# A change to a kernel

A Trainium2 kernel in Tile for eight cores. Each change is traced through the code before it is run; then its result is given, and at the end why.

## The inputs

From the reference program:

~~~python
kernel_name = 'mk_adj_resnorm_d1_adj_64_1c9e1d'
_drawn_inputs = setup_float32
def setup_float32(seed: int = 0):
    np.random.seed(seed)
    _w = jnp.asarray
    def _rec_inputs():
        import jax
        import jax.numpy as jnp
        _gk = jax.random.key(0)
        x = -0.0001071 + 1.001 * jax.random.normal(jax.random.fold_in(_gk, 1), (8, 3000, 64), jnp.float32)
        _w = (1.0 + jnp.arange(3000, dtype=jnp.float32)) ** -0.5
        _w = _w / _w.mean()
        _pij = jnp.clip(0.00133333 * _w[:, None] * _w[None, :], 0.0, 1.0)
        _a = jax.random.uniform(jax.random.fold_in(_gk, 2), (8, 3000, 3000)) < _pij
        _af = _a.astype(jnp.float32)
        adj = _af
        return x, adj
    x, adj = _rec_inputs()
    def _L0_gnn_setup():
        import jax, jax.numpy as jnp
        import numpy as np
        B, N, F = (2, 3000, 64)
        H, OUT, ATT = (4, 16, 16)
        DENSITY = 0.01
        key = jax.random.key(0)
        ks = jax.random.split(key, 6)
        h = jax.random.normal(ks[0], (B, N, F), dtype=jnp.float32)
        a = (jax.random.uniform(ks[1], (B, N, N)) < DENSITY).astype(jnp.float32)
        glorot = lambda k, shape: jax.random.uniform(k, shape, jnp.float32, -1.0, 1.0) * jnp.sqrt(6.0 / (shape[-2] + shape[-1]))
        kernel = glorot(ks[2], (H, F, OUT))
        attention_kernel = glorot(ks[3], (H, F, ATT))
        attention_kernel_2 = glorot(ks[4], (H, F, ATT))
        bias = jax.random.normal(ks[5], (1, 1, H, OUT), dtype=jnp.float32) * 0.01
        return {'h': h, 'a': a, 'kernel': kernel, 'attention_kernel': attention_kernel, 'attention_kernel_2': attention_kernel_2, 'bias': bias}
    _L0_gnn_all = _L0_gnn_setup()
    _L0_gnn_in = {k: v for k, v in _L0_gnn_all.items() if k in ('kernel', 'attention_kernel', 'attention_kernel_2', 'bias', )}
    del _L0_gnn_all
    return {
        "x": x,
        "adj": adj,
        "L0_gnn_kernel": _L0_gnn_in["kernel"],
        "L0_gnn_attention_kernel": _L0_gnn_in["attention_kernel"],
        "L0_gnn_attention_kernel_2": _L0_gnn_in["attention_kernel_2"],
        "L0_gnn_bias": _L0_gnn_in["bias"],
    }
def setup_float32(seed=0):
    import zlib
    import numpy as np
    out = dict(_drawn_inputs(seed))
    spreads = {}
    factors = {'L0_gnn_bias': 8.0}
    for name, (base, spread) in spreads.items():
        noise = np.random.default_rng([zlib.crc32(name.encode()), seed]).standard_normal(out[name].shape)
        drawn = base * np.exp(spread * noise) if base else spread * noise
        out[name] = jnp.asarray(drawn.astype(out[name].dtype))
    for name, factor in factors.items():
        out[name] = (out[name] * factor).astype(out[name].dtype)
    return out
def setup_inputs():
    return {k: jnp.asarray(v).astype(jnp.bfloat16) for k, v in setup_float32(0).items()}
~~~

## The kernel

This version passes the check below.

~~~python
from concourse import mybir
import concourse.bass as bass
BF = mybir.dt.bfloat16
F32 = mybir.dt.float32
I32 = mybir.dt.int32
ACT = mybir.ActivationFunctionType
OP = mybir.AluOpType
AX = mybir.AxisListType
N = 3000
NA = 24
PR = 125
BIG = 1024.0
RUNS = [(1, 3), (2, 2), (3, 2), (4, 4), (6, 3), (8, 41)]
WIDTHS = [8 * w for w, n in RUNS for _ in range(n)]
STARTS = [sum(WIDTHS[:i]) for i in range(len(WIDTHS))]
NS = len(WIDTHS)
PAGES = [(0, 8), (0, 8)] + [(STARTS[i], WIDTHS[i]) for i in range(1, NS)]
NP = len(PAGES)
N1 = 12
N32 = 26
SSTART = []
_s = 0
SUBS = []
for _i, (_c, _w) in enumerate(PAGES):
    SSTART.append(_s)
    for _k in range(1 if _i < N1 else 2):
        SUBS.append((_c + 32 * _k, min(32, _w - 32 * _k)))
        _s += 1
NSS = len(SUBS)
HUB = next(i for i, (c, w) in enumerate(SUBS) if c == 376)
VBLOCKS = [(0, 7), (7, 14), (14, HUB)] + [(j, min(NSS, j + 7)) for j in range(HUB, NSS, 7)]
assert HUB == 18
GBLOCKS = [(0, N1), (12, 28), (28, 44), (44, 60), (60, 80), (80, NSS)]
BATCHES = [(0, 8), (8, 12), (12, 20), (20, 26), (26, 36), (36, 46), (46, 56)]
def input_shard_spec():
    A = ("core_a", "core_b", "hbm")
    return {"x": (A, None, None), "adj": (A, None, None)}
def load_w(nc, t, w, eng):
    eng.dma_start(t, w.rearrange("h f o -> f h o"))
def layer_norm_tail(nc, pool, eps, num, xa, biasb, outt, na, tag):
    y = pool.tile([PR, na, 64], F32, name=tag + "y")
    nc.gpsimd.tensor_tensor(y[:], num, biasb.unsqueeze(1).to_broadcast([PR, na, 64]), op=OP.add)
    nc.scalar.activation(y[:], y[:], ACT.Relu)
    nc.gpsimd.tensor_tensor(y[:], y[:], xa, op=OP.add)
    s = pool.tile([PR, na], F32, name=tag + "s")
    nc.vector.tensor_reduce(s[:], y[:], axis=AX.X, op=OP.add)
    nc.vector.tensor_scalar(s[:], s[:], 1.0 / 64, None, op0=OP.mult)
    nc.gpsimd.tensor_tensor(y[:], y[:], s[:].unsqueeze(2).to_broadcast([PR, na, 64]), op=OP.subtract)
    sq = pool.tile([PR, na, 64], F32, name=tag + "q")
    nc.scalar.activation(sq[:], y[:], ACT.Square)
    v = pool.tile([PR, na], F32, name=tag + "v")
    nc.vector.tensor_reduce(v[:], sq[:], axis=AX.X, op=OP.add)
    nc.scalar.activation(v[:], v[:], ACT.Ln, bias=eps, scale=1.0 / 64)
    nc.scalar.activation(v[:], v[:], ACT.Exp, scale=-0.5)
    nc.gpsimd.tensor_tensor(outt, y[:], v[:].unsqueeze(2).to_broadcast([PR, na, 64]), op=OP.mult)
def dense_all(tc, ins, consts, mine):
    nc = tc.nc
    x, adj = ins["x"], ins["adj"]
    idb, biasb, eps = consts
    adjv = adj[0].rearrange("(p a) m -> a p m", a=24)
    with tc.sbuf_pool(name="dp", bufs=1) as dp:
        x_sb = dp.tile([PR, NA, 64], BF, name="dx")
        nc.sync.dma_start(x_sb[:], x[0].rearrange("(p a) f -> p a f", a=24))
        wq = dp.tile([64, 4, 32], BF, name="dwq")
        wk = dp.tile([64, 4, 32], BF, name="dwk")
        wv = dp.tile([64, 4, 16], BF, name="dwv")
        nc.vector.memset(wq[:], 0.0)
        nc.vector.memset(wk[:], 0.0)
        load_w(nc, wq[:, :, 0:16], ins["L0_gnn_attention_kernel"], nc.sync)
        load_w(nc, wk[:, :, 0:16], ins["L0_gnn_attention_kernel_2"], nc.sync)
        load_w(nc, wv[:], ins["L0_gnn_kernel"], nc.sync)
        xT = dp.tile([64, 24, 125], BF, name="dxT")
        QT = dp.tile([128, 24, 125], BF, name="dQT")
        KT = dp.tile([128, 3000], BF, name="dKT")
        KTv = KT[:].rearrange("k (p a) -> k a p", a=24)
        V = dp.tile([PR, 24, 64], BF, name="dV")
        with tc.psum_pool(name="dps0", bufs=1) as pp:
            for a in range(0, 24, 4):
                tp = pp.tile([64, 4, 128], BF, name="dxtp")
                for k in range(4):
                    nc.tensor.transpose(tp[:, k, 0:125], x_sb[:, a + k, :], idb[0:125, 0:125])
                nc.vector.tensor_copy(xT[:, a:a + 4, :], tp[:, :, 0:125])
                q = pp.tile([128, 4, 125], F32, name="dq")
                nc.tensor.matmul(q[:], lhsT=wq[:].rearrange("f h o -> f (h o)"), rhs=xT[:, a:a + 4, :], start=True, stop=True)
                nc.vector.tensor_copy(QT[:, a:a + 4, :], q[:])
                kk = pp.tile([128, 4, 125], F32, name="dkk")
                nc.tensor.matmul(kk[:], lhsT=wk[:].rearrange("f h o -> f (h o)"), rhs=xT[:, a:a + 4, :], start=True, stop=True)
                nc.vector.tensor_copy(KTv[:, a:a + 4, :], kk[:])
                v = pp.tile([PR, 4, 64], F32, name="dv")
                for k in range(4):
                    nc.tensor.matmul(v[:, k, :], lhsT=xT[:, a + k, :], rhs=wv[:].rearrange("f h o -> f (h o)"), start=True, stop=True)
                nc.vector.tensor_copy(V[:, a:a + 4, :], v[:])
        with tc.psum_pool(name="dps", bufs=1) as pp, tc.For_i(0, 24, 1) as a:
            at = dp.tile([PR, N], BF, name="dat")
            nc.sync.dma_start(at[:], adjv[bass.ds(a, 1)].rearrange("a p m -> (a p) m"))
            qt = dp.tile([128, PR], BF, name="dqt")
            nc.vector.tensor_copy(qt[:], QT[:, bass.ds(a, 1), :].rearrange("k a p -> k (a p)"))
            xa = dp.tile([PR, 1, 64], BF, name="dxa")
            nc.vector.tensor_copy(xa[:], x_sb[:, bass.ds(a, 1), :])
            neg = dp.tile([PR, N], F32, name="dneg")
            nc.vector.tensor_scalar(neg[:], at[:], 0.0, -1e9, op0=OP.is_equal, op1=OP.mult)
            nz = dp.tile([PR, N], BF, name="dnz")
            nc.vector.tensor_scalar(nz[:], at[:], 0.0, None, op0=OP.not_equal)
            o = dp.tile([PR, 1, 64], F32, name="do")
            for h in range(4):
                t = dp.tile([PR, N], F32, name="dt")
                for j in range(6):
                    s = pp.tile([PR, 512], F32, name="ds", bufs=2)
                    nc.tensor.matmul(s[:, 0:500], lhsT=qt[32 * h:32 * h + 32, :],
                                     rhs=KT[32 * h:32 * h + 32, 500 * j:500 * j + 500], start=True, stop=True)
                    nc.vector.tensor_tensor(t[:, 500 * j:500 * j + 500], s[:, 0:500],
                                            at[:, 500 * j:500 * j + 500], op=OP.mult)
                nc.vector.scalar_tensor_tensor(t[:], t[:], 0.2, t[:], op0=OP.mult, op1=OP.max)
                nc.vector.scalar_tensor_tensor(t[:], t[:], 0.25, neg[:], op0=OP.mult, op1=OP.add)
                nmx = dp.tile([PR, 1], F32, name="dnmx")
                nc.vector.tensor_reduce(nmx[:], t[:], axis=AX.X, op=OP.max)
                nc.vector.tensor_scalar(nmx[:], nmx[:], -1.0, None, op0=OP.mult)
                den = dp.tile([PR, 1], F32, name="dden")
                nc.scalar.activation(t[:], t[:], ACT.Exp, bias=nmx[:], accum_out=den[:])
                p = dp.tile([PR, N], BF, name="dpp")
                nc.vector.tensor_tensor(p[:], t[:], nz[:], op=OP.mult)
                pt = dp.tile([PR, 24, 125], BF, name="dpt")
                pv = p[:].rearrange("p (q c) -> p c q", c=24)
                for c in range(0, 24, 4):
                    tp = pp.tile([PR, 4, 128], BF, name="dtp", bufs=2)
                    for k in range(4):
                        nc.tensor.transpose(tp[:, k, 0:125], pv[:, c + k, :], idb[0:125, 0:125])
                    nc.vector.tensor_copy(pt[:, c:c + 4, :], tp[:, :, 0:125])
                num = pp.tile([PR, 16], F32, name="dnum")
                for c in range(24):
                    nc.tensor.matmul(num[:], lhsT=pt[:, c, :], rhs=V[:, c, 16 * h:16 * h + 16],
                                     start=(c == 0), stop=(c == 23))
                nc.vector.reciprocal(den[:], den[:])
                nc.vector.tensor_scalar(o[:, 0, 16 * h:16 * h + 16], num[:], den[:], None, op0=OP.mult)
            res = dp.tile([PR, 1, 64], BF, name="dres")
            layer_norm_tail(nc, dp, eps, o[:], xa[:], biasb, res[:], 1, "dl")
            nc.vector.tensor_copy(mine[:, bass.ds(a, 1), :], res[:])
FORCE_DENSE = False
FOLD = ("pe", "dve", "pe", "dve")
def kernel(tc, ins, outs):
    nc = tc.nc
    out = outs[0]
    nc.scalar.preload_act_table_set("natural_log_exp_and_others")
    with tc.sbuf_pool(name="keep", bufs=1) as keep:
        mine = keep.tile([PR, NA, 64], BF, name="mine")
        flag = keep.tile([1, 1], I32, name="flag")
        idb = keep.tile([128, 128], BF, name="idb")
        biasb = keep.tile([PR, 64], BF, name="biasb")
        eps = keep.tile([PR, 1], F32, name="eps")
        with tc.sbuf_pool(name="main", bufs=1) as pool:
            sparse(tc, ins, out, pool, mine, flag, idb, biasb, eps)
        fl = nc.values_load(flag[0:1, 0:1], min_val=0, max_val=1)
        with tc.If(fl > 0):
            dense_all(tc, ins, (idb, biasb[:], eps[:]), mine)
            with tc.sbuf_pool(name="ex", bufs=1) as ex:
                every = ex.tile([PR, 8, 1536], BF, name="every")
                with tc.collective(replica_groups=[list(range(8))], shared_outs=[every[:]], sems=1) as cc:
                    (recv,) = cc.sems
                    cc.remote_dma_broadcast_einops(every[:], mine[:].rearrange("p a f -> p (a f)"), remote_sem=recv,
                                                   repeat="R p f -> S p R f")
                    cc.wait_inc(recv, 16, acquire=[every[:]])
                nc.sync.dma_start(out.rearrange("r (p a) f -> p r (a f)", a=24), every[:])
def send_out(tc, out, mine, got, gs, extra=None):
    nc = tc.nc
    ev = [t[:, 0:2048].rearrange("p (r f) -> p r f", r=8) for t in got]
    shared = ev + ([extra[0]] if extra else [])
    with tc.collective(replica_groups=[list(range(8))], shared_outs=shared, sems=1) as cc:
        (recv,) = cc.sems
        n = 0
        for e, g in zip(ev, gs):
            n += cc.remote_dma_broadcast_einops(e, mine[:, 4 * g:4 * g + 4, :].rearrange("p a f -> p (a f)"), remote_sem=recv,
                                                repeat="R p f -> S p R f")
        if extra:
            n += cc.remote_dma_broadcast_einops(extra[0], extra[1], remote_sem=recv, repeat="R p f -> S p R f")
        cc.wait_inc(recv, n, acquire=shared)
    ov = out.rearrange("r (p a) f -> p r a f", a=24)
    for e, g in zip(ev, gs):
        nc.sync.dma_start(ov[:, :, 4 * g:4 * g + 4, :], e.rearrange("p r (a f) -> p r a f", a=4))
def sparse(tc, ins, out, pool, mine, flag, idb, biasb, eps):
    nc = tc.nc
    x, adj = ins["x"], ins["adj"]
    adjv = adj[0].rearrange("(p a) m -> a p m", a=24)
    x_sb = pool.tile([PR, NA, 64], BF, name="x_sb")
    nc.sync.dma_start(x_sb[:], x[0].rearrange("(p a) f -> p a f", a=24))
    wqk = pool.tile([64, 2, 64], BF, name="wqk")
    wv = pool.tile([64, 64], BF, name="wv")
    for i, k in enumerate(("L0_gnn_attention_kernel", "L0_gnn_attention_kernel_2")):
        load_w(nc, wqk[:, i, :].rearrange("f (h o) -> f h o", h=4), ins[k], nc.sync)
    load_w(nc, wv[:].rearrange("f (h o) -> f h o", h=4), ins["L0_gnn_kernel"], nc.sync)
    nc.sync.dma_start(biasb[:], ins["L0_gnn_bias"].rearrange("a b h o -> (a b) (h o)").to_broadcast([PR, 64]))
    nc.gpsimd.memset(idb[:], 0.0)
    nc.gpsimd.affine_select(out=idb[:], in_=idb[:], compare_op=OP.not_equal, fill=1.0, base=0,
                            pattern=[[-1, 128]], channel_multiplier=1)
    nc.gpsimd.memset(eps[:], 1e-5)
    hm2 = pool.tile([128, 2, 4], F32, name="hm2")
    nc.gpsimd.memset(hm2[:], 0.25)
    nc.gpsimd.affine_select(out=hm2[:], in_=hm2[:], compare_op=OP.is_ge, fill=0.0, base=0, pattern=[[-64, 2], [-16, 4]], channel_multiplier=1)
    nc.gpsimd.affine_select(out=hm2[:], in_=hm2[:], compare_op=OP.is_ge, fill=0.0, base=15, pattern=[[64, 2], [16, 4]], channel_multiplier=-1)
    hm = pool.tile([128, 4], F32, name="hm")
    nc.gpsimd.tensor_tensor(hm[:], hm2[:, 0], hm2[:, 1], op=OP.add)
    gm = pool.tile([128, 2, 4, 32], BF, name="gm")
    nc.gpsimd.memset(gm[:], 0.0)
    for base in (0, -64):
        nc.gpsimd.affine_select(out=gm[:], in_=gm[:], compare_op=OP.not_equal, fill=BIG, base=base,
                                pattern=[[-32, 2], [0, 4], [-1, 32]], channel_multiplier=1)
    tri = pool.tile([PR, 128], BF, name="tri")
    nc.gpsimd.memset(tri[:], 1.0)
    nc.gpsimd.affine_select(out=tri[:], in_=tri[:], compare_op=OP.is_ge, fill=0.0, base=0,
                            pattern=[[1, 128]], channel_multiplier=-1)
    iotaE = pool.tile([PR, 32, 2], BF, name="iotaE")
    nc.gpsimd.iota(iotaE[:], pattern=[[1, 32], [0, 2]], base=1, channel_multiplier=0, allow_small_or_imprecise_dtypes=True)
    iotaP = pool.tile([128, 128, 2], BF, name="iotaP")
    nc.gpsimd.iota(iotaP[:], pattern=[[1, 128], [0, 2]], base=1, channel_multiplier=0, allow_small_or_imprecise_dtypes=True)
    pidx = pool.tile([PR, 1], BF, name="pidx")
    nc.gpsimd.iota(pidx[:], pattern=[[0, 1]], base=1, channel_multiplier=1, allow_small_or_imprecise_dtypes=True)
    qmv = pool.tile([128, 2], F32, name="qmv")
    nc.gpsimd.memset(qmv[:], 0.0)
    nc.gpsimd.memset(qmv[64:128, 0:1], -1.0)
    nc.gpsimd.memset(qmv[0:64, 1:2], -1.0)
    QK = pool.tile([PR, NA, 2, 64], BF, name="QK")
    GW = pool.tile([128, NSS, 4, 32], BF, name="GW")
    VB = pool.tile([128, NSS, 68], BF, name="VB")
    hv = pool.tile([128, 4, 16], BF, name="hv")
    nc.gpsimd.memset(hv[:], 1.0)
    nc.gpsimd.affine_select(out=hv[:], in_=hv[:], compare_op=OP.is_ge, fill=0.0, base=0, pattern=[[-32, 4], [0, 16]], channel_multiplier=1)
    nc.gpsimd.affine_select(out=hv[:], in_=hv[:], compare_op=OP.is_ge, fill=0.0, base=31, pattern=[[32, 4], [0, 16]], channel_multiplier=-1)
    RBs = [pool.tile([PR, (NP - N32) // 2, 4, 32, 2], BF, name=f"RB{i}") for i in range(2)]
    P24 = [pool.tile([128, 10, 4, 32], BF, name=f"P24_{i}") for i in range(3)]
    for t in RBs:
        nc.gpsimd.memset(t[:].rearrange("p q k e s -> p (q k) e s")[:, :, 24:32, :], 0.0)
    for t in P24:
        nc.gpsimd.memset(t[:].rearrange("p q k e -> p (q k) e")[:, :, 24:32], 0.0)
    for b, (i0, i1) in enumerate(VBLOCKS):
        if i0 >= HUB and b % 2:
            nc.gpsimd.memset(VB[:, i0:i1, 0:64], 0.0)
    hvh = pool.tile([128, HUB, 4, 16], BF, name="hvh")
    for i in range(HUB):
        w = SUBS[i][1]
        nc.gpsimd.affine_select(out=hvh[:, i], in_=hv[:], compare_op=OP.is_ge, fill=0.0, base=w - 1,
                                pattern=[[32, 4], [0, 16]], channel_multiplier=-1)
    nc.gpsimd.tensor_copy(VB[:, 0:HUB, 64:68], hvh[:, :, :, 0])
    nc.gpsimd.tensor_copy(VB[:, HUB:NSS, 64:68], hv[:, :, 0].unsqueeze(1).to_broadcast([128, NSS - HUB, 4]))
    with tc.sbuf_pool(name="work", bufs=1) as wk, tc.psum_pool(name="ps", bufs=1) as pp:
        xTt = wk.tile([128, NP, 68], BF, name="Osb", bufs=2)
        xT = xTt[:].rearrange("p a f -> p (a f)")[0:64, 0:N]
        xTv = xT.rearrange("k (p a) -> k a p", a=24)
        KTt = wk.tile([128, NP // 2, 128, 2], BF, name="RT")
        KT = KTt[:].rearrange("p a b c -> p (a b c)")[:, 0:NSS * 32].rearrange("p (s i) -> p s i", i=32)
        wkf = wk.tile([64, 2, 64], BF, name="wkf")
        nc.vector.tensor_copy(wkf[:], wqk[:, 1:2, :].to_broadcast([64, 2, 64]))
        for g in range(6):
            a = 4 * g
            tp = pp.tile([128, 4, 256], BF, name="misc", bufs=2)
            for k in range(4):
                nc.tensor.transpose(tp[0:64, k, 0:125], x_sb[:, a + k, :], idb[0:125, 0:125])
            xc = wk.tile([64, 4, 128], BF, name="xc", bufs=2)
            nc.scalar.copy(xc[:, :, 0:125], tp[0:64, :, 0:125])
            nc.vector.tensor_copy(xTv[:, a:a + 4, :], tp[0:64, :, 0:125])
            qkt = pp.tile([128, 512], F32, name="gp", bufs=2)
            qk = qkt[0:PR].rearrange("p (k t m) -> p k t m", k=4, t=2)
            for k in range(4):
                nc.tensor.matmul(qk[:, k], lhsT=xc[:, k, 0:125], rhs=wqk[:], start=True, stop=True)
            nc.scalar.copy(QK[:, a:a + 4], qk)
        def key_table():
            for i0 in range(0, NSS, 16):
                i1 = min(NSS, i0 + 16)
                ktt = pp.tile([128, 512], F32, name="gp", bufs=2)
                kt = ktt[:].rearrange("p (s i) -> p s i", i=32)
                for i in range(i0, i1):
                    if i < HUB:
                        nc.tensor.matmul(kt[:, i - i0, :], lhsT=wkf[:].rearrange("f t o -> f (t o)"), rhs=xT[:, SUBS[i][0]:SUBS[i][0] + 32], start=True, stop=True)
                j0 = max(i0, HUB)
                if j0 < i1:
                    nc.tensor.matmul(kt[:, j0 - i0:i1 - i0, :], lhsT=wkf[:].rearrange("f t o -> f (t o)"), rhs=xT[:, SUBS[j0][0]:SUBS[j0][0] + 32 * (i1 - j0)], start=True, stop=True)
                nc.scalar.copy(KT[:, i0:i1, :], kt[:, 0:i1 - i0, :])
        def score_weights(b):
            i0, i1 = GBLOCKS[b]
            for u in range(2):
                r, mr = (slice(0, 64), slice(64, 128)) if u == 0 else (slice(64, 128), slice(0, 64))
                if b == 0:
                    gw = GW[:, i0:i1].rearrange("p (s u) h i -> p s u h i", u=2)[:, :, u]
                    kt = KT[r, i0:i1].rearrange("p (s u) i -> p s u i", u=2)[:, :, u]
                    for h in range(4):
                        if u == 0:
                            nc.vector.tensor_scalar(gw[r, :, h, :], kt, hm[r, h:h + 1], None, op0=OP.mult)
                        else:
                            nc.scalar.mul(gw[r, :, h, :], kt, hm[r, h:h + 1])
                    nc.gpsimd.tensor_copy(gw[mr].rearrange("p s h i -> p s (h i)"),
                                          gm[mr, 0].rearrange("p h i -> p (h i)").unsqueeze(1).to_broadcast([64, (i1 - i0) // 2, 128]))
                else:
                    gw = GW[:, i0:i1].rearrange("p (s u t) h i -> p s u t h i", u=2, t=2)[:, :, u]
                    kt = KT[r, i0:i1].rearrange("p (s u t) i -> p s u t i", u=2, t=2)[:, :, u]
                    for h in range(4):
                        if u == 0:
                            nc.vector.tensor_scalar(gw[r, :, :, h, :], kt, hm[r, h:h + 1], None, op0=OP.mult)
                        else:
                            nc.scalar.mul(gw[r, :, :, h, :], kt, hm[r, h:h + 1])
                    nc.gpsimd.tensor_copy(gw[mr].rearrange("p s t h i -> p s (t h i)"),
                                          gm[mr].rearrange("p t h i -> p (t h i)").unsqueeze(1).to_broadcast([64, (i1 - i0) // 4, 256]))
        def value_weights(b):
            i0, i1 = VBLOCKS[b]
            vpt = pp.tile([128, 512], F32, name="acc", bufs=2)
            vp = vpt[:].rearrange("p (s f) -> p s f", f=64)
            for i in range(i0, i1):
                c = SUBS[i][0]
                for h in range(4):
                    nc.tensor.matmul(vp[32 * h:32 * h + 32, i - i0, :], lhsT=xT[:, c:c + 32], rhs=wv[:], start=True, stop=True,
                                     tile_position=(0, 32 * h))
            if i0 < HUB:
                nc.vector.tensor_tensor(VB[:, i0:i1, 0:64], vp[:, 0:i1 - i0, :], hvh[:, i0:i1].rearrange("p s h o -> p s (h o)"), op=OP.mult)
            elif b % 2 == 0:
                nc.vector.tensor_tensor(VB[:, i0:i1, 0:64], vp[:, 0:i1 - i0, :],
                                        hv[:].rearrange("p h o -> p (h o)").unsqueeze(1).to_broadcast([128, i1 - i0, 64]), op=OP.mult)
            else:
                for h in range(4):
                    nc.scalar.copy(VB[32 * h:32 * h + 32, i0:i1, 16 * h:16 * h + 16], vp[32 * h:32 * h + 32, 0:i1 - i0, 16 * h:16 * h + 16])
        groups(tc, out, pool, wk, pp, mine, flag, idb, biasb, eps, x_sb, adjv, tri, iotaE, iotaP, pidx, qmv, QK, GW, VB, RBs, P24,
               key_table, score_weights, value_weights)
def groups(tc, out, pool, wk, pp, mine, flag, idb, biasb, eps, x_sb, adjv, tri, iotaE, iotaP, pidx, qmv, QK, GW, VB, RBs, P24,
           key_table, score_weights, value_weights):
    nc = tc.nc
    na = N32 // 2
    nb = NP // 2 - na
    rmax = wk.tile([PR, NP // 2, 4, 2], BF, name="rmax")
    st = [dict() for _ in range(6)]
    cnts = [0]
    def fold(g, k):
        S = st[g]
        if k == 0:
            S["at"] = []
            S["cnt"] = wk.tile([PR, 4, 375], BF, name="cnt")
        at = pool.tile([PR, N], BF, name="at", bufs=9)
        S["at"].append(at)
        nc.sync.dma_start(at[:], adjv[4 * g + k])
        if g:
            return
        how = FOLD[k]
        if how == "pe":
            fo = pp.tile([128, 512], F32, name="misc", bufs=2)
            for j in range(8):
                nc.tensor.matmul(fo[:, 0:375], lhsT=idb[0:PR, :], rhs=at[:, j:N:8], start=(j == 0), stop=(j == 7))
            nc.scalar.copy(S["cnt"][:, k, :], fo[0:PR, 0:375])
        else:
            eng = nc.vector if how == "dve" else nc.gpsimd
            ft = wk.tile([PR, na, 4, 32, 2], BF, name="RA", bufs=2)
            f = ft[:].rearrange("p q k e s -> p (q k e s)")[:, 0:1500].rearrange("p (u w) -> p u w", w=4)
            av = at[:].rearrange("p (u w) -> p u w", w=8)
            eng.tensor_tensor(f, av[:, :, 0:4], av[:, :, 4:8], op=OP.add)
            eng.tensor_tensor(f[:, :, 0:2], f[:, :, 0:2], f[:, :, 2:4], op=OP.add)
            eng.tensor_tensor(S["cnt"][:, k, :], f[:, :, 0], f[:, :, 1], op=OP.add)
    def piece(g, m):
        S = st[g]
        k, part = divmod(m, 3)
        if part == 0:
            fold(g, k)
        at, cnt, o = S["at"][k], S["cnt"], 125 * part
        fo = pp.tile([128, 512], F32, name="misc", bufs=2)
        for j in range(8):
            nc.tensor.matmul(fo[:, 0:125], lhsT=idb[0:PR, :], rhs=at[:, 8 * o + j:8 * o + 1000:8], start=(j == 0), stop=(j == 7))
        if part == 0:
            nc.scalar.copy(cnt[:, k, o:o + 125], fo[0:PR, 0:125])
        else:
            nc.vector.tensor_copy(cnt[:, k, o:o + 125], fo[0:PR, 0:125])
        if part == 2:
            strips(g, slice(k, k + 1))
    def warm(n):
        for _ in range(n):
            fo = pp.tile([128, 512], F32, name="misc", bufs=2)
            nc.tensor.matmul(fo[:], lhsT=idb[:], rhs=GW[:, 0:4].rearrange("p s h i -> p (s h i)"), start=True, stop=True)
    def strips(g, ks):
        S = st[g]
        if "c" not in S:
            S["c"] = wk.tile([PR, 4, NS], BF, name="c")
        w, n = RUNS[-1]
        eng = nc.gpsimd if g else nc.vector
        nk = ks.stop - ks.start
        src = S["cnt"][:, ks, 375 - w * n:].rearrange("p k (n w) -> p k n w", w=w)
        c4 = wk.tile([PR, nk, n, 4], BF, name="c4")
        eng.tensor_tensor(c4[:], src[:, :, :, 0:4], src[:, :, :, 4:8], op=OP.add)
        eng.tensor_tensor(c4[:, :, :, 0:2], c4[:, :, :, 0:2], c4[:, :, :, 2:4], op=OP.add)
        eng.tensor_tensor(S["c"][:, ks, NS - n:], c4[:, :, :, 0], c4[:, :, :, 1], op=OP.add)
    def rank(g):
        S = st[g]
        cnt = S["cnt"]
        if g == 0:
            strips(g, slice(0, 4))
        c = S["c"]
        s0 = u0 = 0
        for w, n in RUNS:
            src = cnt[:, :, u0:u0 + w * n].rearrange("p k (n w) -> p k n w", w=w)
            if w == 1:
                nc.vector.tensor_copy(c[:, :, s0:s0 + n], src[:, :, :, 0])
            elif w < 8:
                with nc.allow_low_precision("integers up to 64"):
                    nc.vector.tensor_reduce(c[:, :, s0:s0 + n], src, axis=AX.X, op=OP.add)
            s0 += n
            u0 += w * n
        ind = wk.tile([PR, 4, NS], BF, name="ind")
        nc.vector.tensor_scalar(ind[:], c[:], 0.0, None, op0=OP.is_gt)
        rkt = pp.tile([128, 512], F32, name="misc", bufs=2)
        rk = rkt[:, 0:4 * NS].rearrange("p (k s) -> p k s", k=4)
        nc.tensor.matmul(rk, lhsT=tri[:], rhs=ind[:], start=True, stop=True)
        rho = wk.tile([PR, NP // 2, 4, 2], BF, name="rho")
        S["rho"] = rho
        nc.vector.tensor_tensor(rho[:, 1:].rearrange("p q k s -> p k q s"),
                                rk[0:PR, :, 1:].rearrange("p k (q s) -> p k q s", s=2),
                                ind[:, :, 1:].rearrange("p k (q s) -> p k q s", s=2), op=OP.mult)
        nc.vector.tensor_tensor(rho[:, 0, :, 0], rk[0:PR, :, 0], ind[:, :, 0], op=OP.mult)
        nc.vector.tensor_scalar(rho[:, 0, :, 1], rho[:, 0, :, 0], -32.0, None, op0=OP.add)
        if g == 0:
            nc.vector.tensor_copy(rmax[:], rho[:])
        else:
            nc.vector.tensor_tensor(rmax[:], rmax[:], rho[:], op=OP.max)
    def onehot(g, part):
        S = st[g]
        if part == 0:
            S["RA"] = wk.tile([PR, na, 4, 32, 2], BF, name="RA", bufs=2)
        q0, q1 = ((0, 7), (7, 13), (13, 21), (21, 28))[part]
        t, b, e = (S["RA"], 0, 32) if part < 2 else (RBs[g % 2], na, 24)
        n = (q1 - q0) * 4
        nc.vector.tensor_tensor(
            t[:, q0 - b:q1 - b].rearrange("p q k e s -> p (q k) e s")[:, :, 0:e, :],
            iotaE[:, 0:e, :].unsqueeze(1).to_broadcast([PR, n, e, 2]),
            S["rho"][:, q0:q1].rearrange("p q k s -> p (q k) s").unsqueeze(2).to_broadcast([PR, n, e, 2]),
            op=OP.is_equal)
    def Rof(g, pg):
        return st[g]["RA"][:, pg // 2, :, :, pg % 2] if pg < N32 else RBs[g % 2][:, pg // 2 - na, :, :, pg % 2]
    def Rpar(g, p0, npr, k, e, u):
        t, q = (st[g]["RA"], p0 // 2) if p0 < N32 else (RBs[g % 2], p0 // 2 - na)
        return t[:, q:q + npr, k, 0:e, u]
    def row_index(g, p0, p1):
        S = st[g]
        if p0 == 0:
            S["ri"] = pp.tile([128, 512], F32, name="acc", bufs=2)
        ri = S["ri"]
        for pg in range(p0, p1):
            nc.tensor.matmul(ri[:, pg:pg + 1], lhsT=Rof(g, pg).rearrange("p k e -> p (k e)"), rhs=pidx[:], start=True, stop=True)
        if p1 == NP:
            rix = wk.tile([128, NP // 2, 2], BF, name="rix")
            S["rix"] = rix
            nc.vector.tensor_copy(rix[:].rearrange("p q s -> p (q s)"), ri[:, 0:NP])
            S["RT"] = wk.tile([128, NP // 2, 128, 2], BF, name="RT")
    def transposed(g, i):
        S = st[g]
        q0, q1 = 7 * i, 7 * i + 7
        nc.vector.tensor_tensor(S["RT"][:, q0:q1], iotaP[:].unsqueeze(1).to_broadcast([128, q1 - q0, 128, 2]),
                                S["rix"][:, q0:q1].unsqueeze(2).to_broadcast([128, q1 - q0, 128, 2]), op=OP.is_equal)
    def load_slots(g, p0, p1):
        S = st[g]
        ats = S["at"]
        if p0 == 0:
            S["O"] = wk.tile([128, NP, 68], BF, name="Osb", bufs=2)
        E = 32 if p0 < N32 else 24
        npr = (p1 - p0) // 2
        qm = pp.tile([128, 2, 512], F32, name="qm")
        qmv_ = [qm[:, u, 0:4 * npr * E].rearrange("p (k q e) -> p k q e", k=4, q=npr) for u in range(2)]
        lo, hi = slice(0, 64), slice(64, 128)
        for k in range(4):
            for u in range(2):
                nc.tensor.matmul(qmv_[u][hi if u else lo, k], lhsT=QK[:, 4 * g + k, 0, :], rhs=Rpar(g, p0, npr, k, E, u), start=True, stop=True)
        for q in range(npr):
            for k in range(4):
                for u in range(2):
                    c0 = PAGES[p0 + 2 * q + u][0]
                    nc.tensor.matmul(qmv_[u][lo if u else hi, k, q], lhsT=ats[k][:, c0:c0 + 64], rhs=Rof(g, p0 + 2 * q + u)[:, k, 0:E], start=True, stop=True)
        qs = wk.tile([128, 2, 512], BF, name="qs", bufs=3)
        for u in range(2):
            nc.vector.tensor_scalar(qs[:, u, 0:4 * npr * E], qm[:, u, 0:4 * npr * E], qmv[:, u:u + 1], None, op0=OP.add)
        S[("qs", p0)] = [qs[:, u, 0:4 * npr * E].rearrange("p (k q e) -> p q k e", k=4, q=npr) for u in range(2)]
    def scores(g, p0, g0, g1):
        S = st[g]
        E = 32 if p0 < N32 else 24
        E4 = 4 * E
        ns = 1 if p0 < N1 else 2
        per = 512 // E4
        qsv = S[("qs", p0)]
        nq = (g1 - g0) * ns
        es = [wk.tile([128, 1024], BF, name=n, bufs=2) for n in ("e1", "e2")]
        for b0 in range(0, nq, per):
            b1 = min(nq, b0 + per)
            gp = pp.tile([128, 512], F32, name="gp", bufs=2)
            for q in range(b0, b1):
                pr = g0 - p0 + q // ns
                nc.tensor.matmul(gp[:, (q - b0) * E4:(q - b0 + 1) * E4],
                                 lhsT=GW[:, SSTART[g0] + q].rearrange("p h i -> p (h i)"),
                                 rhs=qsv[pr % 2][:, pr // 2], start=True, stop=True)
            for e, sc in zip(es, (1.0, 0.2)):
                nc.scalar.activation(e[:, b0 * E4:b1 * E4], gp[:, 0:(b1 - b0) * E4], ACT.Exp, scale=sc)
        S[("e", g0)] = es
    def values(g, p0, g0, g1):
        S = st[g]
        E = 32 if p0 < N32 else 24
        E4 = 4 * E
        ns = 1 if p0 < N1 else 2
        npg = g1 - g0
        nq = npg * ns
        e1, e2 = S[("e", g0)]
        if E == 32:
            P = wk.tile([128, 8, 4, 32], BF, name="P32", bufs=2)
        else:
            P = P24[cnts[0] % 3]
            cnts[0] += 1
        nc.vector.tensor_tensor(P[:, 0:nq].rearrange("p q k e -> p (q k) e")[:, :, 0:E],
                                e1[:, 0:nq * E4].rearrange("p (m e) -> p m e", e=E),
                                e2[:, 0:nq * E4].rearrange("p (m e) -> p m e", e=E), op=OP.max)
        for h0 in range(0, npg, 7):
            h1 = min(npg, h0 + 7)
            Ot = pp.tile([128, 512], F32, name="misc", bufs=2)
            O = Ot[:, 0:476].rearrange("p (n f) -> p n f", f=68)
            for q in range(h0 * ns, h1 * ns):
                nc.tensor.matmul(O[:, q // ns - h0, :], lhsT=P[:, q].rearrange("p k e -> p (k e)"), rhs=VB[:, SSTART[g0] + q, :],
                                 start=(q % ns == 0), stop=(q % ns == ns - 1))
            nc.scalar.copy(S["O"][:, g0 + h0:g0 + h1, :], O[:, 0:h1 - h0, :])
    def scatter(g, ks, p0, p1):
        S = st[g]
        if "num" not in S:
            S["num"] = wk.tile([PR, 4, 68], F32, name="num", bufs=2)
        if p0 == 0:
            for k in ks:
                S[("acc", k)] = pp.tile([128, 512], F32, name="acc" if k < 2 or len(ks) == 2 else "gp", bufs=2)
        for pg in range(p0, p1):
            for k in ks:
                r = slice(32 * k, 32 * k + 32)
                nc.tensor.matmul(S[("acc", k)][:, 0:68], lhsT=S["RT"][r, pg // 2, :, pg % 2], rhs=S["O"][r, pg, :],
                                 start=(pg == 0), stop=(pg == NP - 1))
        if p1 == NP:
            for k in ks:
                nc.scalar.copy(S["num"][:, k, :], S[("acc", k)][0:PR, 0:68])
    def finish(g):
        num = st[g]["num"]
        rden = wk.tile([PR, 4, 4], F32, name="rden")
        nc.vector.tensor_scalar(rden[:], num[:, :, 64:68], 1e-30, None, op0=OP.max)
        nc.vector.reciprocal(rden[:], rden[:])
        nv = num[:, :, 0:64]
        nc.gpsimd.tensor_tensor(nv.rearrange("p k (h o) -> p k h o", h=4), nv.rearrange("p k (h o) -> p k h o", h=4),
                                rden[:].unsqueeze(3).to_broadcast([PR, 4, 4, 16]), op=OP.mult)
        layer_norm_tail(nc, wk, eps[:], nv, x_sb[:, 4 * g:4 * g + 4, :], biasb[:], mine[:, 4 * g:4 * g + 4, :], 4, "ln")
    def norms(part, n2):
        a = 2 * part
        sq = wk.tile([PR, 4, 64], F32, name="lnq")
        v = QK[:, a:a + 2].rearrange("p a t f -> p (a t) f")
        nc.gpsimd.tensor_tensor(sq[:], v, v, op=OP.mult)
        nc.vector.tensor_reduce(n2[:, a:a + 2].rearrange("p a t h -> p (a t h)"), sq[:].rearrange("p a (g o) -> p (a g) o", o=16), axis=AX.X, op=OP.add)
    n2 = wk.tile([PR, NA, 2, 4], F32, name="n2")
    subs = []
    for p0, p1 in BATCHES:
        step = (8 if p0 < N32 else 10) // (1 if p0 < N1 else 2)
        subs += [(p0, p1, g0, min(g0 + step, p1)) for g0 in range(p0, p1, step)]
    assert len(subs) == 12
    stream = [(g,) + x for g in range(6) for x in subs]
    cut3 = (0, 19, 38, NP)
    cut2 = (0, 28, NP)
    def extras(g, i):
        if g < 5:
            m = (i + 4) % 12
            if i < 8:
                piece(g + 1, m)
            elif g < 4:
                piece(g + 2, m)
            else:
                warm(2)
            if i == 8:
                rank(g + 1)
            if i in (9, 10, 11):
                onehot(g + 1, i - 9)
            if g > 0:
                if i == 0:
                    onehot(g, 3)
                if i < 3:
                    row_index(g - 1, cut3[i], cut3[i + 1])
                if i in (3, 4, 5, 6):
                    transposed(g - 1, i - 3)
                if i in (8, 9):
                    scatter(g - 1, (0, 1), cut2[i - 8], cut2[i - 7])
                if i in (10, 11):
                    scatter(g - 1, (2, 3), cut2[i - 10], cut2[i - 9])
            if g > 1 and i == 0:
                finish(g - 2)
            if g == 4 and i >= 8:
                norms(i - 8, n2)
        else:
            if i < 11:
                warm(2)
            if i < 4:
                norms(4 + 2 * i, n2)
                norms(5 + 2 * i, n2)
            if i == 0:
                onehot(5, 3)
                finish(3)
                row_index(4, 0, NP)
            if i in (1, 2):
                transposed(4, 2 * i - 2)
                transposed(4, 2 * i - 1)
            if i in (2, 3):
                scatter(4, (0, 1), (0, 28)[i - 2], (28, NP)[i - 2])
            if i in (4, 5):
                scatter(4, (2, 3), (0, 28)[i - 4], (28, NP)[i - 4])
            if i == 6:
                row_index(5, 0, NP)
                finish(4)
            if i in (7, 8, 9, 10):
                transposed(5, i - 7)
            if i == 5:
                send((0, 1, 2, 3), True)
            if i == 11:
                send((4,))
    def flags():
        m3 = wk.tile([PR, 5], F32, name="m3")
        r2 = rmax[:].rearrange("p q k s -> p (q k s)")
        nc.vector.tensor_reduce(m3[:, 0:1], r2[:, 8:N32 * 4], axis=AX.X, op=OP.max)
        nc.vector.tensor_reduce(m3[:, 1:2], rmax[:, 0, :, 1], axis=AX.X, op=OP.max)
        nc.vector.tensor_reduce(m3[:, 2:3], r2[:, N32 * 4:], axis=AX.X, op=OP.max)
        for t in range(2):
            nc.vector.tensor_reduce(m3[:, 3 + t:4 + t], n2[:, :, t, :], axis=AX.XY, op=OP.max)
        m3b = wk.tile([PR, 5], BF, name="m3b")
        nc.vector.tensor_copy(m3b[:], m3[:])
        mm = wk.tile([1, 5], F32, name="mm")
        mtt = pp.tile([128, 512], F32, name="misc", bufs=2)
        for t in range(4):
            nc.tensor.matmul(mtt[0:1, t * 128:t * 128 + PR], lhsT=m3b[:, t:t + 1], rhs=idb[0:PR, 0:PR], start=True, stop=True)
        nc.vector.tensor_reduce(mm[:, 0:4], mtt[0:1].rearrange("p (t m) -> p t m", t=4)[:, :, 0:PR], axis=AX.X, op=OP.max)
        mt2 = pp.tile([128, 512], F32, name="misc", bufs=2)
        nc.tensor.matmul(mt2[0:1, 0:PR], lhsT=m3b[:, 4:5], rhs=idb[0:PR, 0:PR], start=True, stop=True)
        nc.vector.tensor_reduce(mm[:, 4:5], mt2[0:1, 0:PR], axis=AX.X, op=OP.max)
        fb = wk.tile([1, 4], F32, name="fb")
        nc.vector.tensor_scalar(fb[:, 0:2], mm[:, 0:2], 32.5, None, op0=OP.is_gt)
        nc.vector.tensor_scalar(fb[:, 2:3], mm[:, 2:3], 24.5, None, op0=OP.is_gt)
        nc.vector.tensor_tensor(fb[:, 3:4], mm[:, 3:4], mm[:, 4:5], op=OP.mult)
        nc.vector.tensor_scalar(fb[:, 3:4], fb[:, 3:4], 57600.0, None, op0=OP.is_le)
        nc.vector.tensor_scalar(fb[:, 3:4], fb[:, 3:4], -1.0, 1.0, op0=OP.mult, op1=OP.add)
        fm = wk.tile([1, 1], F32, name="fm")
        nc.vector.tensor_reduce(fm[:], fb[:], axis=AX.X, op=OP.max)
        if FORCE_DENSE:
            nc.vector.memset(fm[:], 1.0)
        ffs = wk.tile([1, 16], BF, name="ffs")
        nc.vector.tensor_copy(ffs[:], fm[:].to_broadcast([1, 16]))
        return ffs
    def send(gs, with_flags=False):
        got = [pool.tile([PR, N], BF, name="at", bufs=9) for _ in gs]
        if not with_flags:
            send_out(tc, out, mine, got, gs)
            return
        ffs = flags()
        ffa = wk.tile([1, 8, 16], BF, name="ffa")
        send_out(tc, out, mine, got, gs, (ffa[:], ffs[:]))
        fr = wk.tile([1, 1], F32, name="fr")
        nc.vector.tensor_reduce(fr[:], ffa[:], axis=AX.XY, op=OP.max)
        nc.vector.tensor_copy(flag[:], fr[:])
    for k in range(4):
        fold(0, k)
    key_table()
    score_weights(0)
    rank(0)
    for i in range(4):
        onehot(0, i)
    load_slots(0, *BATCHES[0])
    gb, vb = [1], [0]
    for m in range(4):
        piece(1, m)
    todo = [(g, p0, p1) for g in range(6) for p0, p1 in BATCHES][1:]
    for j, (g, p0, p1, g0, g1) in enumerate(stream):
        if todo and (j + 1 == len(stream) or stream[j + 1][:3] != (g, p0, p1)):
            load_slots(*todo.pop(0))
        scores(g, p0, g0, g1)
        if g == 0:
            need = SSTART[min(g1 + 5, NP - 1)]
            while gb[0] < len(GBLOCKS) and GBLOCKS[gb[0]][0] <= need:
                score_weights(gb[0])
                gb[0] += 1
            need = SSTART[g1] if g1 < NP else NSS
            while vb[0] < len(VBLOCKS) and VBLOCKS[vb[0]][0] < need:
                value_weights(vb[0])
                vb[0] += 1
        if j > 0:
            pg_, pp0, _, pg0, pg1 = stream[j - 1]
            values(pg_, pp0, pg0, pg1)
        if j > 0:
            extras(stream[j - 1][0], (j - 1) % 12)
    g, p0, _, g0, g1 = stream[-1]
    values(g, p0, g0, g1)
    extras(5, 11)
    scatter(5, (0, 1, 2, 3), 0, NP)
    finish(5)
    send((5,))
~~~

## The check

Each version is built for the chip and then run in the instruction-level simulator with its race detector on. The run must end, and the outputs must be finite and agree with the reference within bounds. A version can fail by a data race, a semaphore race, a deadlock, NaN or inf, wrong values, a read of memory that it has not written, or a refusal by the build. The simulator fills memory that was never written with NaN and refuses most reads of bytes that still belong to an earlier tile. Tile gives a tile its slot at its first write; tiles of one tag take their slots in the order in which the code first writes them, while other ready work may be reordered; a deadlock over slots is found when the kernel is built.

## Change 1, to the kernel above

~~~diff
--- before.py
+++ after.py
@@ -443,7 +443,8 @@
     def transposed(g, i):
         S = st[g]
         q0, q1 = 7 * i, 7 * i + 7
-        nc.vector.tensor_tensor(S["RT"][:, q0:q1], iotaP[:].unsqueeze(1).to_broadcast([128, q1 - q0, 128, 2]),
+        eng = nc.gpsimd if i % 2 else nc.vector
+        eng.tensor_tensor(S["RT"][:, q0:q1], iotaP[:].unsqueeze(1).to_broadcast([128, q1 - q0, 128, 2]),
                                 S["rix"][:, q0:q1].unsqueeze(2).to_broadcast([128, q1 - q0, 128, 2]), op=OP.is_equal)
     def load_slots(g, p0, p1):
         S = st[g]
~~~

### Trace

1. The diff has one hunk, in `transposed(g, i)`. The `is_equal` that writes `S["RT"][:, q0:q1]` goes to `nc.gpsimd` for odd `i` and stays on `nc.vector` for even `i`. Buffers touched: `RT` (tag "RT", one slot, [128, NP//2, 128, 2] BF), `iotaP` (SBUF, BF), `rix` (SBUF, BF, one slot). No shape, tag, pool, semaphore or PSUM tile changes.

2. Shapes by hand. RUNS counts are 3+2+2+4+3+41 = 55, so NS = 55, NP = 2 + 54 = 56 and NP//2 = 28. For i = 0..3, q0:q1 is 0:7, 7:14, 14:21, 21:28. The odd calls write 7:14 and 21:28. Each operand is [128, 7, 128, 2], so the ranges are disjoint and together cover all 28.

3. Does GpSimd touch PSUM here? `S["rix"]` is `rix = wk.tile([128, NP // 2, 2], BF, name="rix")`, from the SBUF pool `work`; the PSUM tile `ri` is read only by `nc.vector.tensor_copy(rix[:]..., ri[:, 0:NP])`. `iotaP` and `RT` are SBUF as well. The PSUM ban is not met.

4. Is a `tensor_tensor` with `is_equal` on bf16 legal on GpSimd? The kernel already runs `nc.gpsimd.tensor_tensor` with `add`, `subtract` and `mult`, including broadcast operands such as `s[:].unsqueeze(2).to_broadcast([PR, na, 64])`. `affine_select` uses compare ops there, but that is another instruction. No printed `tensor_tensor` on GpSimd carries a compare op. The Trainium skill names compare among VectorE's elementwise work and, for GpSimd, describes `TENSOR_TENSOR` as an elementwise path computing in fp32; it does not list the ALU operations that path accepts. Whether the build accepts `is_equal` there is thus not settled by a printed line, and remains the open risk.

5. Access-pattern rank. The output slice [128, 7, 128, 2] is contiguous per partition. `iotaP` has a zero step over 7, then 256 contiguous elements. `rix[:, q0:q1]` unsqueezed is [7 step 2, 128 step 0, 2 step 1], three free dims. The ranks are those of the passing Vector call. A four-dim broadcast also runs on GpSimd in `finish`: `rden[:].unsqueeze(3).to_broadcast([PR, 4, 4, 16])`, three free dims as written. Rank adds no form beyond that of the Vector call.

6. Values. `iotaP` holds 1..128, exact in bf16; `rix` holds a row index up to 125 or 0, exact too. Equality yields 1.0 or 0.0 in fp32, then bf16. If executed, the result is bit-identical on either engine.

7. Ordering of write against readers. `scatter` reads `S["RT"][r, pg // 2, :, pg % 2]` on TensorE. Could it read a half before GpSimd has written it? For g = 1, `transposed(0, 0..3)` comes at i = 3..6 and `scatter(0, ...)` at i = 8..11. Tile tracks RAW on each tile access and emits the semaphores, so the matmuls wait on both writers. No hand-written semaphore is involved.

8. Slot reuse. `RT` has one slot, first taken by `KTt`, then by each g's RT. The first write of a new RT is `transposed(g, 0)`, still Vector; the release depends on all accessors of the old tile, the last `scatter` matmuls among them. The GpSimd call at i = 1 comes later in code. For g = 5, `transposed(4, 0..3)` run at i = 1, 2 and `transposed(5, ...)` at i = 7..10, after `scatter(4, ...)` has ended at i = 5. `rix` for group 5 is a new tile in the one `rix` slot, first written at i = 6 by `row_index(5, 0, NP)`, and must now wait for GpSimd's read in `transposed(4, 3)`, through the release of the old tile.

9. Can this close a slot cycle? GpSimd's new work needs only `rix` and the RT slot, both freed by work earlier in code. Its queue neighbours include `strips` for later groups and `finish`; `finish(g)` needs `num`, from a `scatter` traced before it. At g = 5, `finish(4)` at i = 6 waits on `scatter(4, (2, 3))` at i = 5, which needs `transposed(4, 3)`, ahead of it. At the end, `transposed(5, 3)` at i = 10 precedes `send((4,))` at i = 11, and nothing it needs lies after. No cycle forms.

10. Core-to-core staleness on GpSimd: the cores may drift, but partition p of the new output reads only partition p of `iotaP` and `rix`. `iotaP` was written by `iota` in the same lanes. The two-input GpSimd instruction may block on the shared port pair, which costs time only.

11. Weighing. Ordering, slots, values and memory spaces close on printed lines. The riskiest new access is the GpSimd `is_equal` write of `RT`, closed as to races by Tile's dependency tracking and as to memory by `rix` being an SBUF tile. What stays open is whether the build takes a compare op in `tensor_tensor` on GpSimd. The forecast is a pass, with a build refusal as the main alternative.

Verdict before the run: it passes the check (chance of passing: 66 in 100).

### Result

The version was refused by the build.

~~~text
AssertionError: tensor_tensor on nc.gpsimd: is_equal with in0 dt.bfloat16, in1 dt.bfloat16 and out dt.bfloat16 has no Pool-engine datapath: with a floating-point out the Pool engine runs only pow, or add, subtract and mult on floating-point inputs (neuron-cc: NCC_IBIR766 "the Pool engine only supports pow/add/subtract/mult for float TensorTensor", or NCC_IXCG966 / NCC_IXCG083 when in0 is a 32- or 64-bit integer); use nc.vector.tensor_tensor
~~~

## Why change 1 failed

Another version passed the same check. Against the failing version (the hunks that bear on the fault; 6 others are left out):

~~~diff
--- before.py
+++ after.py
@@ -443,8 +444,7 @@
     def transposed(g, i):
         S = st[g]
         q0, q1 = 7 * i, 7 * i + 7
-        eng = nc.gpsimd if i % 2 else nc.vector
-        eng.tensor_tensor(S["RT"][:, q0:q1], iotaP[:].unsqueeze(1).to_broadcast([128, q1 - q0, 128, 2]),
+        nc.vector.tensor_tensor(S["RT"][:, q0:q1], iotaP[:].unsqueeze(1).to_broadcast([128, q1 - q0, 128, 2]),
                                 S["rix"][:, q0:q1].unsqueeze(2).to_broadcast([128, q1 - q0, 128, 2]), op=OP.is_equal)
     def load_slots(g, p0, p1):
         S = st[g]
~~~

The build stops at the odd calls of `transposed`. With `eng = nc.gpsimd if i % 2 else nc.vector`, the calls with `i` = 1 and 3 issue `eng.tensor_tensor(S["RT"][:, q0:q1], ...)` with `op=OP.is_equal` on the Pool engine. `RT`, `iotaP` and `rix` are all declared `BF`, which matches the message's "in0 dt.bfloat16, in1 dt.bfloat16 and out dt.bfloat16".

The deciding rule comes from the message: with a floating-point output, a Pool `tensor_tensor` runs only pow, or add, subtract and mult on floating-point inputs. A compare is none of these. The Trainium skill page on GPSIMD describes that elementwise path as fp32 but gives no list of its operations.

In the passing kernel the same `is_equal` was always on `nc.vector`, and every printed `tensor_tensor` on `nc.gpsimd` uses `OP.add`, `OP.subtract` or `OP.mult`.

The repair's hunk in `transposed` deletes the `eng` line and writes `nc.vector.tensor_tensor` again. That removes the refused instruction, so it is a cure. It restores the original engine choice and therefore gives up the offload.

On a chip. The build refuses this version, so no program exists and nothing reaches a chip.

The trace in hindsight. Step 4 found the place and the question, whether `is_equal` is legal for a Pool `tensor_tensor`, and left it open; step 11 then forecast a pass on it. The printed lines leaned the other way: each Pool `tensor_tensor` carries `OP.add`, `OP.subtract` or `OP.mult`, while each tensor compare, as in `onehot` and `transposed`, runs on `nc.vector`. `affine_select` takes compare operations on Pool, but it is a different instruction, as step 4 said. The exact list of operations is printed only in the message.

Step 9 has a smaller slip: it puts `strips` for later groups beside the new work but omits the gpsimd half of `norms`, `nc.gpsimd.tensor_tensor(sq[:], v, v, op=OP.mult)`. That does not alter the outcome. The shapes in step 2 recount correctly: 55 strips, 56 pages, and pieces 7:14 and 21:28 on Pool.

To carry over. When a `tensor_tensor` moves from the Vector engine to Pool, check the ALU operation together with the dtypes: with a floating-point output, Pool takes only pow, or add, subtract and mult on floating-point inputs, so a bf16 `is_equal` is refused.
